# A change to a kernel

A Trainium2 kernel in raw Bass. Each change is traced through the code before it is run; then its result is given, and at the end why.

## The inputs

From the reference program:

~~~python
kernel_name = 'mk_xattn_ffn_d2_seqx_r8_c159d5'
~~~

The reference program's inputs, by name, type and shape:

~~~text
x: float32 [32, 64, 512]
ctx_4096: float32 [32, 64, 512]
mask_BxSxS2_ff1: float32 [32, 64, 64]
mask_1x1xSxS2_ff0: float32 [1, 1, 64, 64]
L0_xattn_wq: float32 [512, 4096]
L0_xattn_wk: float32 [512, 1024]
L0_xattn_wv: float32 [512, 1024]
L0_xattn_wo: float32 [4096, 512]
L0_ffn_qweight_gu: uint32 [64, 2752]
L0_ffn_qzeros_gu: uint32 [4, 344]
L0_ffn_scales_gu: float32 [4, 2752]
L0_ffn_g_idx_gu: int32 [512]
L0_ffn_qweight_down: uint32 [172, 512]
L0_ffn_qzeros_down: uint32 [10, 64]
L0_ffn_scales_down: float32 [10, 512]
L0_ffn_g_idx_down: int32 [1376]
L1_xattn_q_proj_w: float32 [4096, 512]
L1_xattn_k_proj_w: float32 [1024, 512]
L1_xattn_v_proj_w: float32 [1024, 512]
L1_xattn_o_proj_w: float32 [512, 4096]
L1_xattn_q_norm_w: float32 [128]
L1_xattn_k_norm_w: float32 [128]
L1_ffn_Wq: float32 [64, 512]
L1_ffn_Wr: float32 [48, 64]
L1_ffn_aux_keys: float32 [128, 64]
L1_ffn_aux_values: float32 [128, 512]
L1_ffn_Wvd: float32 [32, 512]
L1_ffn_Wvu: float32 [512, 32]
L1_ffn_Wu1: float32 [128, 512]
L1_ffn_bu1: float32 [128]
L1_ffn_Wu2: float32 [1, 128]
L1_ffn_bu2: float32 [1]
L1_ffn_gate_w1: float32 []
L1_ffn_gate_bias: float32 []
L1_ffn_log_rel: float32 [128]
~~~

## The kernel

This version passes the check below. Parts that the changes do not touch are left out, as marked.

~~~python
from contextlib import ExitStack
import numpy as np
import concourse.bass as bass
from concourse import mybir
F32 = mybir.dt.float32
F16 = mybir.dt.float16
BF16 = mybir.dt.bfloat16
U32 = mybir.dt.uint32
I32 = mybir.dt.int32
U8 = mybir.dt.uint8
ALU = mybir.AluOpType
ACTF = mybir.ActivationFunctionType
AX = mybir.AxisListType.X
RMAX = bass.bass_isa.ReduceOp.max
NB, SQ, D = 32, 64, 512
T = NB * SQ
NH, NKV, DH = 32, 8, 128
KT = D // 128
TC = 512
NC = T // TC
# ... lines 21 to 53 left out
def build(nc, din, out):
    ctx = ExitStack()
    with ctx:
# ... lines 57 to 63 left out
        PE, ACT, DVE, POOL, SP = Queue(), Queue(), Queue(), Queue(), Queue()
# ... lines 65 to 71 left out
            ACT.wait(*w)
            return ACT.put(lambda e: e.activation(o, i, f, **kw), sem)
        def tt(o, a, b, op, sem=None, w=(), q=None):
            q = q or DVE
            q.wait(*w)
            return q.put(lambda e: e.tensor_tensor(o, a, b, op), sem)
        def ts(o, a, s1, s2, op0, op1, sem=None, w=(), q=None):
            q = q or DVE
            q.wait(*w)
            if op1 is None:
                return q.put(lambda e: e.tensor_scalar(o, a, s1, None, op0), sem)
            return q.put(lambda e: e.tensor_scalar(o, a, s1, s2, op0, op1), sem)
        def stt(o, a, s, b, op0, op1, sem=None, w=()):
            DVE.wait(*w)
            return DVE.put(lambda e: e.scalar_tensor_tensor(o, a, s, b, op0, op1), sem)
        def red(o, i, op, sem=None, w=(), absv=False):
            DVE.wait(*w)
            if absv:
                return DVE.put(lambda e: e.tensor_reduce(o, i, AX, op, apply_absolute_value=True), sem)
            return DVE.put(lambda e: e.tensor_reduce(o, i, AX, op), sem)
        def recip(o, i, sem=None, w=()):
            DVE.wait(*w)
            return DVE.put(lambda e: e.reciprocal(o, i), sem)
        def fill(o, v, sem=None, w=(), q=None):
            q = q or DVE
            q.wait(*w)
            return q.put(lambda e: e.memset(o, v), sem)
        def dma(o, i, sem, w=(), q=None):
            q = q or SP
            q.wait(*w)
            return q.put(lambda e: e.dma_start(o, i), sem, 16)
        def allmax(o, i, sem, w=()):
            POOL.wait(*w)
            return POOL.put(lambda e: e.partition_all_reduce(o, i, 128, RMAX), sem)
        X = sb("X", [128, T // 128, D], F32)
        CTB = sb("CTB", [128, 4096 * NC], F16)
        XTB = sb("XTB", [128, 4096 * NC], F16)
        WB = [sb(f"WB{i}", [128, 10240], F16) for i in range(2)]
        STG = sb("STG", [128, 4096], F32)
        AR = sb("AR", [128, 11776], F32)
        LNB = sb("LNB", [128, 2, D], F32)
        CST = sb("CST", [128, 516], F32)
        SHC = sb("SHC", [128, 1], U32)
        SML = sb("SML", [128, 256], F32)
        ONEB = sb("ONEB", [128, 2], BF16)
        PB = [ctx.enter_context(nc.psum_tensor(f"PB{i}", [128, 512], F32)) for i in range(8)]
        def parts(buf):
            return [[buf[:, (2 * c + n) * 2048:(2 * c + n + 1) * 2048].rearrange("p (k t) -> p k t", k=KT)
                     for c in range(NC)] for n in range(2)]
        CT, XT = parts(CTB), parts(XTB)
        IDN = CST[:, 0:128]
        COST, SINT = CST[:, 128:192], CST[:, 192:256]
        COSK, SINK = CST[:, 256:384], CST[:, 384:512]
        IDXG, IDXD = CST[:, 512:513], CST[:, 513:514]
        ONEF = CST[:, 514:515]
        small = [0]
        def sm(n):
            a = small[0]
            small[0] += n
            assert small[0] <= 256
            return SML[:, a:a + n]
        arena = [0]
        def view(words, dt, **dims):
            a = arena[0]
            arena[0] += words
            assert arena[0] <= 11776, arena[0]
            v = AR[:, a:a + words]
            return v if dt == F32 else v.bitcast(dt)
        def wset(i):
            w = WB[i]
            q = [w[:, n * 2048:(n + 1) * 2048].rearrange("p (k n) -> p k n", k=4) for n in range(2)]
            kv = [w[:, 4096 + n * 1024:4096 + (n + 1) * 1024].rearrange("p (k n) -> p k n", k=4) for n in range(2)]
            o = [w[:, 6144 + n * 2048:6144 + (n + 1) * 2048].rearrange("p (k n) -> p k n", k=4) for n in range(2)]
            return q, kv, o
        WSET = [wset(0), wset(1)]
        bank_free = [()] * 8
        class Ring:
            def __init__(self, banks):
                self.banks, self.n = banks, 0
            def take(self):
# ... lines 152 to 157 stand in the diff
        ring = Ring(list(range(8)))
        c_cst = dma(CST[:, :], din["const_f"], S("cst"))
        c_sh = dma(SHC[:, :], din["const_u"], S("cst2"))
        XM = [None] * 16
        xv = din["x"].rearrange("(t p) d -> p t d", p=128)
        def load_x(c):
            m = dma(X[:, 4 * c:4 * c + 4, :], xv[:, 4 * c:4 * c + 4, :], S(f"x{c}"))
            for t in range(4):
                XM[4 * c + t] = m
        c_one = fill(ONEB[:, :], 1.0, S("one"))
        NRM = sm(4)
        def norm_scale(p, r, am, mark, mul=1.0):
            a = allmax(NRM[:, 0:1], am, S("ns_all"), [mark] + norm_scale.last)
            a = ts(NRM[:, 1:2], NRM[:, 0:1], 2.0 ** -100, 2.0 ** 100, ALU.max, ALU.min, S("ns"), [a])
            a = ts(NRM[:, 2:3].bitcast(U32), NRM[:, 1:2].bitcast(U32), 0x7F800000, None, ALU.bitwise_and, None,
                   S("ns"), [a])
            a = ts(p, NRM[:, 2:3], mul, None, ALU.mult, None, S("ns"), [a])
            b = recip(r, p, S("ns"), [a])
            norm_scale.last = [b]
            return b
        norm_scale.last = []
        class Stage:
            free = [()] * 8
            n = 0
            area = [STG[:, 0:2048], STG[:, 2048:4096]] + \
                [b[:, 4096 * c:4096 * c + 4096].bitcast(F32) for c in (2, 3) for b in (XTB, CTB)] + \
                [AR[:, 3072:5120], AR[:, 8704:10752]]
        def stage(i=None):
            if i is None:
                i = Stage.n % 2
                Stage.n += 1
            SP.wait(*Stage.free[i])
            return i, Stage.area[i]
        def finish(steps):
            for _ in steps:
                pass
        def chain(*gens):
            for g in gens:
                yield from g
        CTP, CTR, AMX = sm(4), sm(4), sm(2)
        CT_ready = [None] * NC
        CT_used = [[] for _ in range(NC)]
        CT_scaled = [None] * NC
        am_free = [(), ()]
        def ctx_steps(c, q=None):
            i, st = stage()
            m = dma(st.rearrange("p (k t) -> p k t", k=4),
                    din["ctxT"].rearrange("(k p) t -> p k t", p=128)[:, :, c * TC:(c + 1) * TC], S(f"stg{i}"))
            yield
            a = red(AMX[:, 1:2], st, ALU.max, S("amx"), [m] + list(am_free[1]), absv=True)
            yield
            b = norm_scale(CTP[:, c:c + 1], CTR[:, c:c + 1], AMX[:, 1:2], a)
            am_free[1] = [b]
            CT_scaled[c] = b
            hi, lo = [[CT[n][c][:, k, :] for k in range(KT)] for n in range(2)]
            src = [st[:, k * TC:(k + 1) * TC] for k in range(KT)]
            h = [act(hi[k], src[k], ACTF.Copy, S("ct_hi"), [b] + CT_used[c], scale=CTR[:, c:c + 1]) for k in range(KT)]
            if q is POOL:
                h = [act(src[k], src[k], ACTF.Copy, S("ct_hi"), [h[k]], scale=CTR[:, c:c + 1]) for k in range(KT)]
            for half in range(2):
                yield
                for k in (2 * half, 2 * half + 1):
                    if q is POOL:
                        l = tt(lo[k], src[k], hi[k], ALU.subtract, S("ct_lop"), [h[k]], q=POOL)
                    else:
                        l = stt(lo[k], src[k], CTR[:, c:c + 1], hi[k], ALU.mult, ALU.subtract, S("ct_lo"), [h[k], b])
            Stage.free[i] = CT_ready[c] = [h[-1], l]
        LNS, LNM, LNV, LNR, LNC = sm(24), sm(8), sm(4), sm(4), sm(4)
        ln_free = [[], []]
        XT_ready = [None] * NC
        XT_used = [[] for _ in range(NC)]
        c_half = fill(LNC[:, :], -0.5, S("one"))
        lns_free = [[]]
        def tile_stats(c, t):
            return DVE_bn(LNS[:, 6 * t:6 * t + 6], X[:, 4 * c + t, :], [XM[4 * c + t]] + lns_free[0])
        def ln_stats(c, todo=range(4)):
            for t in todo:
                a = tile_stats(c, t)
            a = (S("ln"), S("ln").count)
            for t in range(4):
# ... lines 238 to 246 left out
        def ln_steps(c):
            r = ln_stats(c)
            yield
            late = []
            for half in range(2):
                tiles, ns = (2 * half, 2 * half + 1), []
                for t in tiles:
                    ns.append(ts(LNB[:, t % 2, :], X[:, 4 * c + t, :], LNM[:, 2 * t:2 * t + 1], LNR[:, t:t + 1],
                                 ALU.subtract, ALU.mult, S("ln_x"), [r] + ln_free[t % 2]))
                lns_free[0] = [ns[-1]]
                for f in late:
                    f()
                late = []
                yield
                for t, n in zip(tiles, ns):
                    i, bank = ring.take()
                    for k in range(KT):
                        m = tp(bank[:, k * 128:(k + 1) * 128], LNB[:, t % 2, k * 128:(k + 1) * 128], IDN, S("ln_t"),
                               [n, c_cst])
                    ln_free[t % 2] = [m]
                    src = bank[:, :].rearrange("p (k t) -> p k t", k=4)
                    hi, lo = [XT[n][c][:, :, t * 128:(t + 1) * 128] for n in range(2)]
                    h = act(hi, src, ACTF.Copy, S("xt_hi"), [m] + XT_used[c])
                    def low(i=i, src=src, hi=hi, lo=lo, h=h):
                        l = tt(lo, src, hi, ALU.subtract, S("xt_lo"), [h])
                        ring.release(i, l)
                        XT_ready[c] = [h, l]
                    late.append(low)
                yield
            for f in late:
                f()
            yield
        QT = [view(1024, F16) for _ in range(2)]
        KTT = [view(256, F16) for _ in range(2)]
        V = [[view(256, F16).rearrange("p (t d) -> p t d", t=4) for _ in range(2)] for _ in range(2)]
        KF = view(512, F32).rearrange("p (t d) -> p t d", t=4)
        KR = view(512, F32).rearrange("p (t d) -> p t d", t=4)
        M1 = [view(512, F32) for _ in range(2)]
# ... lines 285 to 287 left out
        PT = [view(512, F16).rearrange("p (a b n) -> p a b n", a=2, b=4) for _ in range(2)]
        AT = [view(1024, F16).rearrange("p (h t) -> p h t", h=4) for _ in range(2)]
# ... lines 290 to 306 left out
        class G:
            w_used = [[], [], [], [], [], []]
# ... lines 309 to 322 left out
        def prep_steps(L, g, kind, place=None, q_lo=None):
# ... lines 324 to 358 left out
            used = G.w_used[par * 3 + kind]
# ... lines 360 to 382 left out
        G.co_used = [[], []]
        PWN = sm(4)
        def kv_proj(L, g, c, uv, co_ready, between):
# ... lines 386 to 390 left out
            for half in range(2):
                i, bank = ring.take()
                PE.wait(*ready)
                for t2 in range(2):
# ... lines 395 to 397 left out
                    for k in range(KT):
# ... lines 399 to 425 left out
            G.w_used[par * 3 + 1] = CT_used[c] = [m]
# ... lines 427 to 436 left out
        G.kss_used, G.wqk = [], []
# ... lines 438 to 446 left out
        def q_proj(L, g, c, h, marks):
# ... lines 448 to 452 left out
            for k in range(KT):
# ... lines 454 to 457 left out
            if h == 3:
                G.w_used[par * 3] = [m]
# ... lines 460 to 505 left out
        G.rsq_used = []
# ... lines 507 to 600 left out
        def wo_proj(L, g, c, halves, co_ready, between):
# ... lines 602 to 621 left out
            G.w_used[par * 3 + 2] = [m]
            G.co_used[par] = [a]
        def attention(L, units, during, early=lambda u: False, after_last=lambda t: None, in_first=lambda: None):
# ... lines 625 to 640 left out
            front(0, "kv", in_first)
# ... lines 642 to 652 left out
            for u, (g, c) in enumerate(units):
# ... lines 654 to 664 left out
                steps = during(u)
                q_steps = steps if early(u) else iter(())
# ... lines 667 to 673 left out
                else:
                    wo_proj(L, *waiting, lambda t: next(steps, None))
                    waiting = None
                pt = p_turn(ps)
                if not more:
                    next(steps, None)
                def between(t):
# ... lines 681 to 686 left out
                    next(steps, None)
# ... lines 688 to 692 left out
                if more:
                    next(steps, None)
                    front(u + 1, "qn")
                waiting = (g, c, pv(u % 2, pt + d["v"]), d["co"])
                finish(steps)
# ... lines 698 to 722 left out
        class F:
            tabs, gu_ready, d_ready = [], {}, {}
            gu_used, d_used, h_used, sg_free = [[], [], []], [[], [], []], [[], []], [[], []]
            last = []
        def tables_scales(kind):
# ... lines 728 to 732 left out
            f = fill(dst, 0.0, S("tab_z"), tab_used[kind](), q=POOL)
# ... lines 734 to 741 left out
            F.tabs.append(l)
            yield
        def tables_zeros(kind):
# ... lines 745 to 754 left out
            a = ts(dst, uz, 1.0, None, ALU.add, None, S("tab"), [a] + tab_used[kind]())
            Stage.free[0] = Stage.free[1] = [a]
            F.tabs.append(a)
            yield
        def tables_groups(kind):
# ... lines 760 to 768 left out
            a = ts(dst, gf, idx[0:64, :], None, ALU.is_equal, None, S("tab"), [a, c_cst] + tab_used[kind]())
            Stage.free[0] = Stage.free[1] = [a]
            F.tabs.append(a)
            yield
        def tables_factors():
# ... lines 774 to 776 left out
            F.tabs.append(b)
            yield
        tab_used = [lambda: G.w_used[0] + G.w_used[1], lambda: G.w_used[0] + G.w_used[1] + G.w_used[2]]
        def unpack(q, w, n, zp, sc, hi, lo, free, marks):
            a = ts(q.bitcast(U32), q.bitcast(U32), SHC[0:w, :], 15, ALU.logical_shift_right, ALU.bitwise_and, S("uq"), marks)
            iz, bz = ring.take()
            PE.wait(*F.tabs)
# ... lines 784 to 801 left out
        def dequant_load(s):
# ... lines 803 to 805 left out
            for k in range(KT):
# ... lines 807 to 818 left out
        def dequant(s, k):
            n = sum(step_tiles(s))
            i, q, m = Dq.gu
            cols = [slice(j * INTER + 256 * s, j * INTER + 256 * s + n) for j in range(2)]
            oh = OHG[:, k * 128:(k + 1) * 128]
            marks, last = unpack(q[:, k, :], 128, 2 * n,
                                 [(j * n, oh[0:4, :], ZPT[:, cols[j]]) for j in range(2)],
                                 [(j * n, oh, SCT[:, cols[j]]) for j in range(2)],
                                 GUW[place(s)][0][:, k, 0:2 * n], GUW[place(s)][1][:, k, 0:2 * n], F.gu_used[place(s)], [m, c_sh])
            F.gu_ready[s] = F.gu_ready.get(s, []) + marks
            if k == KT - 1:
                Stage.free[i] = marks
        def dequant_d(s, j):
# ... lines 832 to 834 left out
            marks, last = unpack(q[0:w, j, :], w, 512, [(0, OHD[0:10, f0:f0 + w], ZPD)], [(0, OHD[:, f0:f0 + w], SCD)],
                                 DW[place(s)][0][0:w, j, :], DW[place(s)][1][0:w, j, :], F.d_used[place(s)], [m, c_sh])
            F.d_ready[s] = F.d_ready.get(s, []) + marks
            if j == len(step_tiles(s)) - 1:
                Stage.free[i] = marks
            F.tab_used = [last]
        def ffn_up(s, c):
            n, hb = sum(step_tiles(s)), (4 * s + c) % 2
            hm = []
            for j, w in enumerate(step_tiles(s)):
                bk = []
                for half in range(2):
                    i, bank = ring.take()
                    PE.wait(*F.gu_ready[s], *XT_ready[c])
                    cols = slice(half * n + j * 128, half * n + j * 128 + w)
                    e = 0
                    for k in range(KT):
# ... lines 852 to 858 left out
                a = act(sg[0:w, :], bg[0:w, :], ACTF.Silu, S("silu"), [mg] + F.sg_free[j] + F.tabs, scale=PGU[0:w, :])
# ... lines 860 to 862 left out
                h = act(HB[hb][0][0:w, j, :], sg[0:w, :], ACTF.Copy, S("h_hi"), [b] + F.h_used[hb])
                l = tt(HB[hb][1][0:w, j, :], sg[0:w, :], HB[hb][0][0:w, j, :], ALU.subtract, S("h_lo"), [h], q=POOL)
                F.sg_free[j] = [l]
                hm += [h, l]
            F.gu_used[place(s)] = [mu]
            if s == 4:
                F.gu0_used = [mu]
            XT_used[c] = [mu]
            return hm
        def ffn_down(s, c, hm):
            hb = (4 * s + c) % 2
            tiles = step_tiles(s)
            for t in range(4):
                i, bank = ring.take()
                PE.wait(*F.d_ready[s], *hm)
                e, last = 0, 3 * len(tiles) - 1
                for j, w in enumerate(tiles):
                    for x, y in ((0, 0), (0, 1), (1, 0)):
                        m = mm(bank[:, :], HB[hb][x][0:w, j, t * 128:(t + 1) * 128], DW[place(s)][y][0:w, j, :],
                               e == 0, e == last, S("y") if e == last else None)
                        e += 1
                xs = X[:, 4 * c + t, :]
                a = stt(xs, bank[:, :], CY[:, :], xs, ALU.mult, ALU.add, S("x_add"), [m, XM[4 * c + t]] + F.tabs)
                ring.release(i, a)
                XM[4 * c + t] = a
            F.h_used[hb] = F.d_used[place(s)] = [m]
            if s == 4:
                F.gu0_used = F.gu0_used + [m]
            F.last = [m, a]
        def ffn(during):
            prev = None
            for s in range(6):
                for c in range(NC):
                    steps = during(s, c)
                    if s < 5 and c == 0:
                        dequant_load(s + 1)
                        dequant_load_d(s + 1)
                    next(steps, None)
                    hm = ffn_up(s, c)
                    next(steps, None)
                    if (s, c) == (5, 3):
                        yield
                    if prev:
                        ffn_down(*prev)
                    next(steps, None)
                    if s < 5:
                        if c < 2:
                            dequant(s + 1, 2 * c)
                            dequant(s + 1, 2 * c + 1)
                        elif c == 2:
                            for j in range(len(step_tiles(s + 1))):
                                dequant_d(s + 1, j)
                    prev = (s, c, hm)
                    finish(steps)
            ffn_down(*prev)
        def setup_l1():
            i, st = stage()
            m = dma(st[:, 0:128], din["qnw"].to_broadcast([128, 128]), S(f"stg{i}"))
            m = dma(st[:, 128:256], din["knw"].to_broadcast([128, 128]), S(f"stg{i}"))
            for half in range(2):
                mk = dma(MASK1[64 * half:64 * half + 64, :], din["mask1"], S("mask1"), G.kf_free)
            w = st[:, 256:384]
            a = tt(w, st[:, 0:128], st[:, 128:256], ALU.mult, S("l1"), [m])
            a = red(AMX[:, 0:1], w, ALU.max, S("amx"), [a] + list(am_free[0]), absv=True)
            b = norm_scale(PWN[:, 0:1], PWN[:, 1:2], AMX[:, 0:1], a)
            am_free[0] = [b]
            a = ts(WQK, w, PWN[:, 1:2], None, ALU.mult, None, S("l1"), [b] + G.kf_free)
            a = ts(PWN[:, 2:3], PWN[:, 0:1], ISQ, None, ALU.mult, None, S("l1"), [a])
            Stage.free[i] = [a]
            G.wqk = [a, mk]
        def some(steps, n):
            for _ in range(n):
                next(steps, None)
                yield
        def call(f, *a):
            f(*a)
            yield
        def in_turn(*gens):
            gens = list(gens)
            while gens:
                for g in list(gens):
                    try:
                        next(g)
                    except StopIteration:
# ... lines 947 to 956 stand in the diff
        wq2, wkv2, wo2 = [prep_steps(0, 2, k) for k in range(3)]
        def start0():
            ctx0, ln0, mask = ctx_steps(0), ln_steps(0), mask_steps(3)
            next(ctx0)
            next(wkv0)
            load_x(0)
            for steps in (wq0, wkv1, wq1, mask, wo0):
                next(steps, None)
            for c in range(1, NC):
                load_x(c)
            for steps in (ctx0, wkv0, ctx0, wkv0, ctx0):
                next(steps, None)
            finish(ctx0)
            finish(wkv0)
            def in_first():
                for steps in (ln0, wq0, ln0, wq0, ln0, wq0):
# ... lines 973 to 979 stand in the diff
            finish(wkv1)
            finish(mask)
            finish(wq1)
            G.at_used = Stage.free[7]
            finish(first)
        def during0(u):
            g, c = units0[u]
            if u < 8:
                if 1 <= u <= 4:
# ... lines 989 to 996 stand in the diff
                if u == 27:
                    return tables_scales(0)
                if u == 28:
                    return chain(tables_zeros(0), tables_groups(0))
                if u == 29:
# ... lines 1002 to 1016 stand in the diff
        wq_b, wkv_b, wo_b = [prep_steps(1, 1, k, None, POOL) for k in range(3)]
        wq_c, wkv_c, wo_c = [prep_steps(1, 2, k) for k in range(3)]
# ... lines 1019 to 1040 stand in the diff
            o = wpos[0]
            wpos[0] += words
            assert wpos[0] <= 4096
            return STG[0:rows, o:o + words]
        WQM = tw(128, 256).rearrange("p (k n) -> p k n", k=4)
        WU1 = tw(128, 512).rearrange("p (k n) -> p k n", k=4)
        AVT = tw(128, 512).rearrange("p (k n) -> p k n", k=4)
        WVD = tw(128, 128).rearrange("p (k n) -> p k n", k=4)
        WRT, AKT = tw(64, 48), tw(64, 128)
        WVU, AV3 = tw(32, 512), tw(128, 512)
        T1T, RKT = tw(32, 128), tw(48, 128)
        WU2, BU1, LREL, BU2, GWT, GBT = tw(128, 2), tw(128, 1), tw(128, 128), tw(128, 1), tw(128, 1), tw(128, 1)
        ALL1 = tw(128, 128)
        M8, MX4, SM4, RC4 = tw(128, 32), tw(128, 4), tw(128, 4), tw(128, 4)
        LNS2, LNM2 = tw(128, 24), tw(128, 8)
        VAR, LGT, GATE = sm(16), sm(16), sm(16)
        TOT = sm(4)
        def tail_place(c):
            x, k = [b[:, c * 4096:(c + 1) * 4096].bitcast(F32) for b in (XTB, CTB)]
            return [x] + [k[:, n * 512:(n + 1) * 512] for n in range(4)] + [x[:, n * 512:(n + 1) * 512] for n in range(4)]
        class R4:
            ready = []
            q, u, rq, w = [None] * NC, [None] * NC, [None] * NC, [None] * NC
        def tail_loads():
            SP.wait(*Stage.free[0], *Stage.free[1])
            for dst, src in (
                (WQM, din["wqm"].rearrange("(k p) n -> p k n", p=128)),
                (WU1, din["wu1"].rearrange("(k p) n -> p k n", p=128)),
                (AVT, din["avT"].rearrange("(k p) n -> p k n", p=128)),
                (WVD, din["wvd"].rearrange("(k p) n -> p k n", p=128)),
                (WRT, din["wrT"]), (AKT, din["akT"]), (WVU, din["wvu"]),
                (WU2[:, 0:1], din["wu2"]), (BU1, din["bu1"]),
                (LREL, din["log_rel"].to_broadcast([128, NSLOT])),
                (BU2, din["bu2"].to_broadcast([128, 1])),
                (GWT, din["gate_w1"].to_broadcast([128, 1])),
                (GBT, din["gate_bias"].to_broadcast([128, 1])),
            ):
                R4.ready = [dma(dst, src, S("tail_w"))]
            R4.ones = fill(ALL1, 1.0, S("tail_one"), list(Stage.free[0]) + list(Stage.free[1]))
        def tail_setup():
            i, bank = ring.take()
            PE.wait(*R4.ready)
            m = mm(bank[0:48, 0:128], WRT, AKT, True, True, S("t_pe"))
            a = act(RKT, bank[0:48, 0:128], ACTF.Copy, S("t_act"), [m] + list(Stage.free[0]) + list(Stage.free[1]))
            ring.release(i, a)
            i, bank = ring.take()
            for k in range(KT):
                m = mm(bank[0:32, 0:128], WVD[:, k, :], AVT[:, k, :], k == 0, k == 3, S("t_pe") if k == 3 else None)
            b = act(T1T, bank[0:32, 0:128], ACTF.Copy, S("t_act"), [m])
            ring.release(i, b)
            yield
            i, bank = ring.take()
            m = mm(bank[:, :], T1T, WVU, True, True, S("t_pe"), [b])
            b = act(AV3, bank[:, :], ACTF.Copy, S("t_act"), [m])
            ring.release(i, b)
            R4.setup = [a, b]
        def tail_front(c, todo=range(4)):
            ht, qy, rq, ug = tail_place(c)[0:4]
            ht = ht.rearrange("p (k t) -> p k t", k=4)
            r = ln_stats(c, todo)
            yield
            for half in range(2):
                tiles, ns = (2 * half, 2 * half + 1), []
                for t in tiles:
                    ns.append(ts(LNB[:, t % 2, :], X[:, 4 * c + t, :], LNM[:, 2 * t:2 * t + 1], LNR[:, t:t + 1],
                                 ALU.subtract, ALU.mult, S("ln_x"), [r] + ln_free[t % 2]))
                lns_free[0] = [ns[-1]]
                vs = []
                for t, n in zip(tiles, ns):
                    b = LNB[:, t % 2, :]
                    vs.append(DVE_bn(LNS2[:, 6 * t:6 * t + 6], b, [n, R4.ones]))
                    xs = X[:, 4 * c + t, :]
                    XM[4 * c + t] = tt(xs, xs, b, ALU.add, S("x_add2"), [n], q=POOL)
                yield
                if half == 0:
                    yield
                for t, n, v in zip(tiles, ns, vs):
                    b = LNB[:, t % 2, :]
                    i, bank = ring.take()
                    for k in range(KT):
# ... lines 1121 to 1129 left out
            if c == NC - 1:
# ... lines 1131 to 1133 left out
            for k in range(KT):
# ... lines 1135 to 1139 left out
            for k in range(KT):
# ... lines 1141 to 1149 left out
        def tail_back(c):
            _, qy, rq, ug, a_, r_, s_, r2_, w_ = tail_place(c)
# ... lines 1152 to 1154 left out
            for t in range(4):
                tok = slice(t * 128, (t + 1) * 128)
                m1 = mm(b_r[:, tok], rq[0:48, tok], RKT, True, True, S("t_pe"))
            ia, b_a = ring.take()
            for t in range(4):
                tok = slice(t * 128, (t + 1) * 128)
                m2 = mm(b_a[:, tok], qy[0:64, tok], AKT, True, True, S("t_pe"))
            il, b_l = ring.take()
            PE.wait(R4.u[c])
            for t in range(4):
                m3 = mm(b_l[:, t:t + 1], ug[:, t * 128:(t + 1) * 128], WU2[:, 0:1], True, True, S("t_pe"))
            lrel = LREL.unsqueeze(1).to_broadcast([128, 4, NSLOT])
            a = stt(r_, b_r[:, :].rearrange("p (t n) -> p t n", t=4), float(1.0 / np.sqrt(np.float32(RDIM))), lrel,
                    ALU.mult, ALU.add, S("t_dve"), [m1] + XT_used[c])
            ring.release(ir, a)
            b = stt(a_, b_a[:, :].rearrange("p (t n) -> p t n", t=4), 0.125, lrel, ALU.mult, ALU.add, S("t_dve"), [m2])
            ring.release(ia, b)
            lg = ts(LGT[:, 4 * c:4 * c + 4], b_l[:, 0:4], BU2, None, ALU.add, None, S("t_dve"), [m3] + R4.ready)
            R4.lg = [lg]
            ring.release(il, lg)
            yield
            for t in range(4):
                x = top8(M8[:, 8 * t:8 * t + 8], r_[:, t, :], [a])
            for t in range(4):
                x = strike(r2_[:, t, :], M8[:, 8 * t:8 * t + 8], r_[:, t, :], [x])
            yield
            x = tt(s_, r2_, r_, ALU.not_equal, S("t_dve"), [x])
            y = ts(r2_, s_, 1.0, BIG, ALU.subtract, ALU.mult, S("t_dve"), [x])
            x = tt(a_, a_, s_, ALU.mult, S("t_dve"), [b, x])
            x = tt(a_, a_, r2_, ALU.add, S("t_dve"), [x, y])
            yield
            x = red(MX4, a_, ALU.max, S("t_dve"), [x])
            x = tt(a_, a_, MX4.unsqueeze(2).to_broadcast([128, 4, NSLOT]), ALU.subtract, S("t_dve"), [x])
            x = act(a_, a_, ACTF.Exp, S("t_act"), [x])
            yield
            x = red(SM4, a_, ALU.add, S("t_dve"), [x])
            x = recip(RC4, SM4, S("t_dve"), [x])
            x = tt(a_, a_, RC4.unsqueeze(2).to_broadcast([128, 4, NSLOT]), ALU.mult, S("t_dve"), [x])
            yield
            yield
            i, bank = ring.take()
            for t in range(4):
                m = tp(bank[:, t * 128:(t + 1) * 128], a_[:, t, :], IDN, S("t_pe"), [x])
            R4.w[c] = act(w_, bank[:, :], ACTF.Copy, S("t_act"), [m])
            ring.release(i, R4.w[c])
            yield
        def tail_values(t):
            i, bank = ring.take()
            c = t // 4
            w_ = tail_place(c)[8]
            m = mm(bank[:, :], w_[:, (t % 4) * 128:(t % 4 + 1) * 128], AV3, True, True, S("t_pe"), [R4.w[c]])
            return t, i, bank, m
        def tail_out(gm, t, i, bank, m):
            xs = X[:, t, :]
            XM[t] = stt(xs, bank[:, :], GATE[:, t:t + 1], xs, ALU.mult, ALU.add, S("fin"), [gm, m, XM[t]])
            ring.release(i, XM[t])
        def top8(o, i, w):
            DVE.wait(*w)
            return DVE.put(lambda e: e.max(o, i), S("t_dve"))
        def strike(o, v, i, w):
            DVE.wait(*w)
            return DVE.put(lambda e: e.match_replace(o, v, i, -3e38), S("t_dve"))
        def gates():
            i, bank = ring.take()
            x = R4.log
            m = mm(bank[:, 0:1], ALL1, TOT[:, 0:1], True, True, S("t_pe"), [x, R4.ones])
            y = ts(TOT[:, 1:2], bank[:, 0:1], 1.0 / T, 1e-6, ALU.mult, ALU.add, S("t_dve"), [m])
            ring.release(i, y)
            y = recip(TOT[:, 2:3], TOT[:, 1:2], S("t_dve"), [y])
            y = ts(GATE, GATE, TOT[:, 2:3], 0.5, ALU.mult, ALU.mult, S("t_dve"), [y, x])
            z = act(VAR, LGT, ACTF.Sigmoid, S("t_act"), [x] + R4.lg)
            y = stt(GATE, VAR, 2.5, GATE, ALU.mult, ALU.add, S("t_dve"), [y, z])
            y = ts(GATE, GATE, 0.0, 5.0, ALU.max, ALU.min, S("t_dve"), [y])
            y = ts(GATE, GATE, 0.5, 1.0 / 1.5, ALU.subtract, ALU.mult, S("t_dve"), [y])
            y = ts(GATE, GATE, 0.0, 1.0, ALU.max, ALU.min, S("t_dve"), [y])
            z = act(VAR, GATE, ACTF.Sigmoid, S("t_act"), [y], scale=GWT, bias=GBT)
            return stt(GATE, VAR, 0.05, VAR, ALU.is_ge, ALU.mult, S("t_dve"), [z])
        late_prep = [prep_steps(1, NKV - 1, k) for k in range(3)]
        front2, back2 = tail_front(2), tail_back(2)
        front3, back3 = tail_front(3, ()), tail_back(3)
# ... lines 1235 to 1250 stand in the diff
                    return tail_front((u - 27) // 2)
# ... lines 1252 to 1260 stand in the diff
                if t > 0:
                    next(front2)
                tile_stats(NC - 1, t)
        if STAGES >= 1:
            start0()
        if STAGES >= 2:
            ends = G.qt_used + G.kt_used + G.v_used[0] + G.v_used[1] + G.pt_used + G.at_used + G.ss_free + \
                G.m1_free[0] + G.m1_free[1] + G.rt_free[0] + G.rt_free[1] + G.kf_free
            Stage.free[6] = ends
            for i in range(2):
                F.gu_used[i] = F.d_used[i] = F.h_used[i] = F.sg_free[i] = ends
            feed = ffn(during_ffn)
# ... lines 1273 to 1279 stand in the diff
                G.rt_free[0] = G.rt_free[1] = G.ss_free = G.sq_used = G.pt_used = G.at_used = F.last
                finish(second)
        ov = out.rearrange("(t p) d -> p t d", p=128)
        if STAGES >= 4:
            for steps in (front2, front3, front2, front3, front3, front3, front3, front3, front2, back2, front3,
                          back2, back2, back2, front3, back2, back2, back3, back2):
                next(steps, None)
            gm = gates()
            ready = [tail_values(t) for t in range(6)]
            finish(back3)
            for t in range(6, 16):
                tail_out(gm, *ready.pop(0))
                ready.append(tail_values(t))
            for r in ready:
                tail_out(gm, *r)
        for t in range(16):
            dma(ov[:, t, :], X[:, t, :], S("out"), [XM[t]])
        SP.wait((S("out"), S("out").count))
        block = ctx.enter_context(nc.Block())
        block.sync(SP.run)
        block.tensor(PE.run)
        block.scalar(ACT.run)
        block.vector(DVE.run)
        block.gpsimd(POOL.run)
def _constants():
    f = np.float32
    inv = f(1.0) / np.power(f(10000.0), np.arange(0, DH, 2, dtype=f) / f(DH)).astype(f)
    ang = np.arange(SQ, dtype=f)[:, None] * inv[None, :]
    cos = np.concatenate([np.cos(ang), np.cos(ang)], axis=-1).astype(f)
    sin = np.concatenate([-np.sin(ang), np.sin(ang)], axis=-1).astype(f)
    c = np.zeros((128, 516), f)
    c[:, 0:128] = np.eye(128)
    c[:, 128:192] = cos.T
    c[:, 192:256] = sin.T
    c[:, 256:384] = np.concatenate([cos, cos], axis=0)
    c[:, 384:512] = np.concatenate([sin, sin], axis=0)
    p = np.arange(128)
    c[:, 512] = np.where((p % 32 < 4) & (p < 64), p % 32, -1)
    c[:, 513] = np.where((p % 32 < 10) & (p < 64), p % 32, -1)
    c[:, 514] = 1.0
    return c, (4 * (p % 8)).astype(np.uint32).reshape(128, 1)
def kernel(**inputs):
    import concourse.bacc as bacc
    from concourse.bass_utils import run_bass_kernel_spmd
    a = {k: np.asarray(v) for k, v in inputs.items()}
    cf, cu = _constants()
    arrays = {
        "const_f": cf,
        "const_u": cu,
        "x": a["x"].reshape(T, D),
        "ctxT": a["ctx_4096"].reshape(T, D).T,
        "mask0": a["mask_BxSxS2_ff1"],
        "mask1": a["mask_1x1xSxS2_ff0"].reshape(SQ, SQ),
        "scales_gu": a["L0_ffn_scales_gu"], "scales_d": a["L0_ffn_scales_down"],
        "qzeros_gu": a["L0_ffn_qzeros_gu"], "qzeros_d": a["L0_ffn_qzeros_down"],
        "qw_gu": a["L0_ffn_qweight_gu"], "qw_d": a["L0_ffn_qweight_down"],
        "gidx_gu": a["L0_ffn_g_idx_gu"], "gidx_d": a["L0_ffn_g_idx_down"],
        "wq0": a["L0_xattn_wq"], "wk0": a["L0_xattn_wk"], "wv0": a["L0_xattn_wv"], "wo0": a["L0_xattn_wo"],
        "wq1": a["L1_xattn_q_proj_w"].T, "wk1": a["L1_xattn_k_proj_w"].T, "wv1": a["L1_xattn_v_proj_w"].T,
        "wo1": a["L1_xattn_o_proj_w"].T, "qnw": a["L1_xattn_q_norm_w"].reshape(1, 128),
        "knw": a["L1_xattn_k_norm_w"].reshape(1, 128),
        "wqm": a["L1_ffn_Wq"].T, "wu1": a["L1_ffn_Wu1"].T, "avT": a["L1_ffn_aux_values"].T,
        "wvd": a["L1_ffn_Wvd"].T, "wrT": a["L1_ffn_Wr"].T, "akT": a["L1_ffn_aux_keys"].T,
        "wvu": a["L1_ffn_Wvu"].T, "wu2": a["L1_ffn_Wu2"].T, "bu1": a["L1_ffn_bu1"].reshape(128, 1),
        "log_rel": a["L1_ffn_log_rel"].reshape(1, NSLOT), "bu2": a["L1_ffn_bu2"].reshape(1, 1),
        "gate_w1": a["L1_ffn_gate_w1"].reshape(1, 1), "gate_bias": a["L1_ffn_gate_bias"].reshape(1, 1),
    }
    arrays = {k: np.ascontiguousarray(v) for k, v in arrays.items()}
    nc = bacc.Bacc("TRN2", target_bir_lowering=False, num_devices=1)
    din = {k: nc.dram_tensor("in_" + k, v.shape, mybir.dt.from_np(v.dtype), kind="ExternalInput").ap()
           for k, v in arrays.items()}
    out = nc.dram_tensor("out_x", (T, D), F32, kind="ExternalOutput").ap()
    build(nc, din, out)
    r = run_bass_kernel_spmd(nc, [{"in_" + k: v for k, v in arrays.items()}], core_ids=[0])
    return r.results[0]["out_x"].reshape(NB, SQ, D)
~~~

## The check

Each version is built for the chip and then run in the instruction-level simulator with its race detector on. The run must end, and the outputs must be finite and agree with the reference within bounds. A version can fail by a data race, a semaphore race, a deadlock, NaN or inf, wrong values, a read of memory that it has not written, or a refusal by the build. The simulator fills memory that was never written with NaN and refuses most reads of bytes that still belong to an earlier tile.

## Change 1, to the kernel above

~~~diff
--- before.py
+++ after.py
@@ -152,6 +152,7 @@
                 i = self.banks[self.n % len(self.banks)]
                 self.n += 1
                 PE.wait(*bank_free[i])
+                bank_free[i] = None
                 return i, PB[i]
             def release(self, i, *marks):
                 bank_free[i] = marks
@@ -947,10 +948,13 @@
                         gens.remove(g)
                         continue
                     yield
-        def after_output():
-            for _ in range(4):
+        def apart(steps):
+            return chain(some(steps, 2), empty(2), some(steps, 2), empty(1), steps)
+        def half_norm(steps, first):
+            return chain(some(steps, 2), empty(1), some(steps, 2)) if first else steps
+        def empty(n=4):
+            for _ in range(n):
                 yield
-        EARLY = (0, 1, 2, 3, 4)
         units0 = [(g, c) for c in range(NC) for g in range(2)] + [(g, c) for g in range(2, NKV) for c in range(NC)]
         wq0, wkv0, wo0 = [prep_steps(0, 0, k, pl) for k, pl in ((0, 2), (1, None), (2, 4))]
         wq1, wkv1, wo1 = [prep_steps(0, 1, k, pl) for k, pl in ((0, 7), (1, 5), (2, None))]
@@ -973,7 +977,7 @@
                     next(steps, None)
                 finish(wq0)
                 finish(ln0)
-            first = attention(0, units0, during0, lambda u: u in EARLY, after_last0, in_first)
+            first = attention(0, units0, during0, lambda u: u < 5 or u >= 28, after_last0, in_first)
             for steps in (ln0, wq0, first, wkv1, first, wkv1, first, wkv1, first, wkv1, first, mask, first, first, first, first,
                           wq1, first, wq1):
                 next(steps, None)
@@ -989,8 +993,8 @@
                     used, i = ((CT_used, 3), (XT_used, 2), (CT_used, 5), (XT_used, 4))[u - 1]
                     used[2 + (u > 2)] = list(Stage.free[i])
                 return (lambda: chain(ctx_steps(1), ln_steps(1), wo0), lambda: in_turn(wo1, ctx_steps(2)),
-                        lambda: ln_steps(2), lambda: ctx_steps(3), lambda: ln_steps(3), lambda: iter(()),
-                        lambda: chain(wq2, wkv2), lambda: chain(after_output(), wo2))[u]()
+                        lambda: apart(ln_steps(2)), lambda: ctx_steps(3), lambda: apart(ln_steps(3)), lambda: iter(()),
+                        lambda: chain(wq2, wkv2), lambda: chain(empty(), wo2))[u]()
             if g + 1 < NKV and c < 3:
                 return prep_steps(0, g + 1, c)
             if STAGES >= 2:
@@ -1002,15 +1006,19 @@
                     return chain(tables_scales(1), tables_factors(), tables_groups(1), tables_zeros(1),
                                  call(dequant_load, 0), call(dequant_load_d, 0))
                 if u == 30:
-                    F.gu_used[2], F.d_used[2] = G.w_used[3], G.w_used[4]
-                    return chain(ln_steps(0), *[call(dequant, 0, k) for k in range(KT)])
+                    return chain(some(ln0, 2), empty(2), ln0, *[call(dequant0, k) for k in range(KT)])
                 if u == 31:
-                    return chain(*[call(dequant_d, 0, j) for j in range(2)], some(ln1, 2))
+                    return chain(empty(5), some(ln1, 2))
             return iter(())
-        ln1, ln2, ln3 = [ln_steps(c) for c in range(1, NC)]
+        def dequant0(k):
+            if k == 0:
+                F.gu_used[2], F.d_used[2] = G.w_used[3], G.w_used[4]
+            dequant(0, k)
+        down0 = [call(dequant_d, 0, j) for j in range(2)]
+        ln0, ln1, ln2, ln3 = [ln_steps(c) for c in range(NC)]
         def after_last0(t):
             if STAGES >= 2:
-                for steps in ((ln1,), (ln1, ln1), (ln1, ln2), (ln2,))[t]:
+                for steps in ((ln1, down0[0]), (ln1, down0[1]), (ln1,), (ln1, ln2))[t]:
                     next(steps, None)
         units1 = [(g, c) for c in range(NC) for g in range(2)] + [(g, c) for g in range(2, NKV - 2) for c in range(NC)] + \
             [(g, c) for c in range(NC) for g in (NKV - 2, NKV - 1)]
@@ -1019,22 +1027,24 @@
         ln_b = [ln_steps(c) for c in range(NC)]
         def during_ffn(s, c):
             if s == 0 and c < 2:
-                return chain(ln2, some(ln3, 1)) if c == 0 else ln3
+                return (chain(ln2, some(ln3, 1)), ln3)[c]
             if STAGES >= 3:
                 if s in (1, 2, 3) and c == 0:
                     for k in range(3):
                         G.w_used[3 + k] = F.gu_used[2] + F.d_used[2]
                     return prep_steps(1, 0, s - 1, 6, POOL)
+                if s == 4 and c == 3:
+                    for k in range(3):
+                        G.w_used[k] = F.tab_used
+                    return chain(call(setup_l1), some(wkv_b, 2))
                 if s == 5:
                     if c == 0:
-                        for k in range(3):
-                            G.w_used[k] = F.tab_used
-                        return chain(wkv_b, call(setup_l1))
+                        return chain(wkv_b, some(wq_b, 2))
                     if c == 1:
                         return chain(wq_b, some(ln_b[0], 1))
                     if c == 2:
-                        return some(ln_b[0], 5)
-                    return chain(ln_b[0], some(ln_b[1], 2))
+                        return chain(some(ln_b[0], 1), empty(1), some(ln_b[0], 2))
+                    return chain(empty(1), ln_b[0], some(ln_b[1], 2))
             return iter(())
         wpos = [0]
         def tw(rows, words):
@@ -1235,16 +1245,16 @@
         def during1(u):
             g, c = units1[u]
             if u < 8:
-                return (lambda: chain(ln_b[1], wo_b), lambda: ln_b[2], lambda: iter(()), lambda: ln_b[3],
-                        lambda: iter(()), lambda: iter(()), lambda: chain(wkv_c, wq_c),
-                        lambda: chain(after_output(), wo_c))[u]()
+                return (lambda: chain(ln_b[1], wo_b), lambda: half_norm(ln_b[2], True), lambda: half_norm(ln_b[2], False),
+                        lambda: half_norm(ln_b[3], True), lambda: half_norm(ln_b[3], False), lambda: iter(()), lambda: chain(wkv_c, wq_c),
+                        lambda: chain(empty(), wo_c))[u]()
             if g + 1 < NKV - 1 and c < 3:
                 return prep_steps(1, g + 1, c)
             if u == 23:
                 return chain(late_prep[0], late_prep[1])
             if STAGES >= 4:
                 if u == 24:
-                    return chain(after_output(), late_prep[2], call(tail_loads))
+                    return chain(empty(), late_prep[2], call(tail_loads))
                 if u == 25:
                     return tail_setup()
                 if u in (27, 29):
@@ -1252,9 +1262,9 @@
                 if u in (28, 30):
                     return tail_back((u - 28) // 2)
                 if u == 31:
-                    return chain(after_output(), some(front2, 2))
+                    return chain(empty(), some(front2, 2))
             elif u == 24:
-                return chain(after_output(), late_prep[2])
+                return chain(empty(), late_prep[2])
             return iter(())
         def after_last1(t):
             if STAGES >= 4:
@@ -1273,7 +1283,7 @@
             next(feed)
             if STAGES >= 3:
                 G.qt_used = G.kt_used = G.v_used[0] = F.gu0_used
-                second = attention(1, units1, during1, lambda u: u in (0, 1, 3, 6, 23) or 27 <= u <= 30, after_last1)
+                second = attention(1, units1, during1, lambda u: u in (0, 6, 23) or 27 <= u <= 30, after_last1)
                 next(second)
             finish(feed)
             if STAGES >= 3:
~~~

### Trace

1. Hunks in order.
 - `Ring.take` sets `bank_free[i] = None`. This touches all 8 PSUM banks' bookkeeping.
 - `after_output` becomes `empty(n)`, and `apart` and `half_norm` are new. They only pace generators.
 - `EARLY` becomes `u < 5 or u >= 28`.
 - `during0` units 2 and 4 pace `ln_steps`. Unit 30 uses the shared `ln0` and `dequant0`. Unit 31 has only `ln1`. `dequant_d(0, j)` moves to `after_last0`.
 - `during_ffn`: `setup_l1`, the `G.w_used` assignment and two steps of `wkv_b` move to (4,3). Two steps of `wq_b` move to (5,0). `ln_b[0]` is spread over (5,1) to (5,3).
 - `during1` splits `ln_b[2]` and `ln_b[3]` over two units each, and the early set of layer 1 shrinks.

2. Does the `None` break an ordinary take? `PE.wait(*None)` raises a Python error if a bank is taken twice with no release between. The initial state is `()`, so the first eight takes pass. `release` stores a tuple again. The guard adds no instruction, so it matters only where eight further takes fall between one take and its release.

3. Count the yields of `ln_steps`:
 - 1 after the statistics
 - 2 after the first `ns`
 - 3 after two takes
 - 4 after `ns` and the first `late`, which releases
 - 5 after two more takes
 - 6 after the last `late`
 Banks are held only between 3 and 4 and between 5 and 6.

4. `apart` gives 1, 2, empty, empty, 3, 4, empty, 5, 6. `half_norm(.., True)` gives 1, 2, empty, 3, 4, and the next unit runs 5, 6. No empty step lies inside a holding interval, so these leave no bank open longer than one gap between `next` calls. `finish(steps)` in the attention loop drains each unit's share.

5. Layer 0 end: is X ready for each statistic? `waiting` is handed to `wo_proj` one unit later. Chunk 0 of g=7 is unit 28, its output is added in unit 29, and `ln0` starts in unit 30. Chunk 1 is added in unit 30, and `ln1` starts in unit 31. Chunk 2 is added in unit 31, and `ln2` first steps at t=3 of `after_last0`. `ln1` gets 2 + 4 = 6 steps, exactly what sets `XT_ready[1]`. `ln3` begins only in `during_ffn(0, 0)`, after the last output. All are traced after their writer.

6. `ln0, ln1, ln2, ln3` and `down0` are assigned after `during0` is defined and after `start0` too. `start0` has a local `ln0` from `ctx0, ln0, mask = ...`, so its name is separate. The closures in `during0` read the outer `ln0` only at unit 30, when `start0()` has been called far below. No unbound name.

7. Does `dequant0` take the right marks? `F.gu_used[2], F.d_used[2] = G.w_used[3], G.w_used[4]` now runs at k=0, later than before, so the marks are at least as recent. It precedes every `dequant(0, k)`, and `down0` runs in `after_last0`, after unit 30 has been drained. `down0[0]` and `down0[1]` each get one `next`, and `call` executes on that first `next`. Therefore `F.d_ready[0]` has both j before `ffn_down(0, 0)`. Stage buffers loaded at unit 29 are freed at k=3 and at the last j. No printed hunk adds a `stage()` call in units 30 or 31.

8. FFN end: does `G.w_used[k] = F.tab_used` at (4,3) see the final table reader? `dequant_d(5, j)` is traced at (4,2), and it sets `F.tab_used = [last]`. `during_ffn(4, 3)` is called afterwards. The gate/up dequant of s=5 was at (4,0) and (4,1), and the Trainium skill says matmuls start and complete in program order, so the last table matmul covers the earlier ones.

9. Stage at (4,3): loads for s=5 took both buffers at (4,0), and their `Stage.free` marks were set at (4,1) and (4,2). `setup_l1`, then `wkv_b`, then `wq_b` take them alternately. `if s < 5 and c == 0` stops any load at (5,0) from landing in the half-finished `wkv_b`. `AMX[:, 0:1]` in `setup_l1` is red, scale and `am_free[0]` in one call, so no other preparation splits it. MASK1 and WQK wait on `G.kf_free` as before; their placement is in left-out lines.

10. `ln_b[0]`: step 1 comes in (5,1) after the rest of `wq_b`. It must be traced after `ffn_down(5, 0)`, which sits between the second and third `next`. That needs at least two yields left in `wq_b` after two were spent. The body of `prep_steps` is left out. `in_first` and `start0` step `wq0` four times before finishing it, which fits four or more yields.

11. The tight place is (5,3). The first `next` is `empty(1)`. After `ffn_up`, the second `next` is step 5 of `ln_b[0]`: it takes banks b and b+1. Then comes the `yield`, and `next(second)` starts layer 1's attention, whose `front(0, "kv", in_first)` reaches `kv_proj` with two takes (`for half in range(2)`). Next `ffn_down(5, 2)` makes four takes. The third `next` runs the lows and releases. The sum is 2 + 2 + 4 = 8: exactly the ring, with no retake of b. One more take in the first leg of attention would meet `None` and stop the build. The lines deciding whether K's transposes also fall before that first yield are left out. `start0` advances `first` in many small legs, which suggests short ones.

12. Is chunk 0 ready for layer 1's q? `ln_b[0]` step 6 and the first two steps of `ln_b[1]` are drained by `finish(feed)` before `second` continues. `ln_b[1]` needs `ffn_down(5, 1)`, traced at (5,2). Ordered.

13. Tail against the guard: `ready` holds 6 banks, and `finish(back3)` takes one more and releases it. The loop releases before each take; t=6 takes the eighth and t=7 meets the bank of the first tile, already released. `gates`, `tail_setup` and the first step of `tail_back` all release what they take.

14. Layer 1: `ln_b[2]` runs 1-4 in unit 1 and 5-6 in unit 2; `ln_b[3]` does so in units 3 and 4. Units 4 and 6 are the first of chunks 2 and 3, whose q front comes after the generators of units 2 and 4 are drained.

15. Weighing: every moved read that is printed follows its writer, and the marks taken later are at least as fresh. The riskiest spot is the bank hold at (5,3), where the visible takes sum to exactly eight and the release in `low` then comes in time. A build stop there is the main alternative, and a too-short `wq_b` is the second. The forecast is a pass.

Verdict before the run: it passes the check (chance of passing: 69 in 100).

### Result

The version passed the check.

## Why change 1 passed

A near version failed with a data race:

~~~text
RaceCondition: Single-core race (core 0)
WRITE(STG) without proper synchronization with prior op WRITE(STG) that updates s_stg1 to 320, but this WRITE only waited on s_stg1 >= 304. Both are SDMA packets (numbered per (queue, engine) ring, over the whole run, in the order their producers registered them): prior is packets on HWDGE queue of SP (qSPDynamicHW) engines 0,1,2,3,4,5,6,7,8,9,10,11,12,13,14,15 (#58 on engine 0); current is packets on HWDGE queue of SP (qSPDynamicHW) engines 0,1,2,3,4,5,6,7,8,9,10,11,12,13,14,15 (#68 on engine 0): same ring (engine 0), but no packet from #58 up to (not including) #68 carries DMB or WB, and a b [cut]
[cut]
~~~

From that version to this one (the hunks that bear on the fault; 5 others are left out):

~~~diff
--- before.py
+++ after.py
@@ -1010,8 +1015,9 @@
                 F.gu_used[2], F.d_used[2] = G.w_used[3], G.w_used[4]
             dequant(0, k)
+        down0 = [call(dequant_d, 0, j) for j in range(2)]
         ln0, ln1, ln2, ln3 = [ln_steps(c) for c in range(NC)]
         def after_last0(t):
             if STAGES >= 2:
-                for steps in ((ln1,), (ln1,), (ln1,), (ln1, ln2))[t]:
+                for steps in ((ln1, down0[0]), (ln1, down0[1]), (ln1,), (ln1, ln2))[t]:
                     next(steps, None)
         units1 = [(g, c) for c in range(NC) for g in range(2)] + [(g, c) for g in range(2, NKV - 2) for c in range(NC)] + \
@@ -1021,7 +1027,6 @@
         ln_b = [ln_steps(c) for c in range(NC)]
         def during_ffn(s, c):
-            if s == 0 and c < 3:
-                return (chain(call(dequant_d, 0, 0), some(ln2, 1), call(dequant_d, 0, 1), some(ln2, 2)),
-                        chain(empty(1), ln2, some(ln3, 2)), chain(empty(1), ln3))[c]
+            if s == 0 and c < 2:
+                return (chain(ln2, some(ln3, 1)), ln3)[c]
             if STAGES >= 3:
                 if s in (1, 2, 3) and c == 0:
~~~

The easiest place to break is the hand-over of the two staging halves from the step-0 FFN weights to the step-1 weights. `ffn` calls `dequant_load(s + 1)` and `dequant_load_d(s + 1)` before the first `next(steps, None)` of (0, 0). `stage()` waits only on the marks in `Stage.free[i]` at that moment. For the down weights those marks are replaced by `Stage.free[i] = marks` in `dequant_d`, at its last j.

The near version ran `call(dequant_d, 0, 0)` and `call(dequant_d, 0, 1)` inside `during_ffn(0, 0)`, after both loads had been queued. The step-1 load therefore took a half whose free marks predated the step-0 load. The message fits: a write to STG waited for `s_stg1 >= 304`, while the prior write brings it to 320, one DMA of 16 later. The pair is likely the down loads of steps 0 and 1; the message names only STG and `s_stg1`.

Here `((ln1, down0[0]), (ln1, down0[1]), (ln1,), (ln1, ln2))[t]` runs both calls in the last output projection of layer 0, before `ffn` starts. The new loads then wait on the consumers of the old data, which themselves wait for its DMA. The rule comes from the code and the message; the Trainium skill agrees that sharing a DMA queue does not order two DMAs.

On a chip. No chip run of this version is shown, and a pass in the simulator leaves that open.

The trace in hindsight. The forecast was right, but the trace closed the decisive risk only in part. Step 7 placed `down0` in `after_last0` and noted that the stage is freed at the last j. It tied this to `ffn_down(0, 0)`, not to the earlier `dequant_load_d(1)` that opens (0, 0). Step 9 made that stage check for step 5 only.

Step 10 is false in "step `wq0` four times before finishing it". The printed calls are one in the first loop of `start0`, one in the `(ln0, wq0, first, ...)` loop and three in `in_first`: five. As each is `next(steps, None)`, they prove no yield count.

Step 10 rested on the left-out `prep_steps`, and step 11 on the left-out `front`. The pass settles that the build meets no `None` bank and that the simulator finds no race there.

To carry over. When a consumer that frees a staging buffer is moved between generator steps, check that it is traced before the next load into that buffer, not merely before the matmul that uses its result.
